# A change to a kernel

A Trainium2 kernel in raw Bass. Each change is traced through the code before it is run; then its result is given, and at the end why.

## The inputs

From the reference program:

~~~python
kernel_name = 'mk_conv_preact_d4_conv_nchw256_r4_1f32fe'
~~~

The reference program's inputs, by name, type and shape:

~~~text
x: float32 [16, 64, 16, 16]
L0_conv_pre_w: float32 [64, 64]
L0_conv_pre_b: float32 [64]
L0_conv_pre_gn_g: float32 [64]
L0_conv_pre_gn_b: float32 [64]
L0_conv_sp_w1: float32 [64, 16]
L0_conv_sp_b1: float32 [16]
L0_conv_sp_w2: float32 [16, 16]
L0_conv_sp_b2: float32 [16]
L0_conv_alpha_w: float32 [16, 24]
L0_conv_alpha_b: float32 [24]
L0_conv_mu_w: float32 [16, 24]
L0_conv_mu_b: float32 [24]
L0_conv_sigma_w: float32 [16, 24]
L0_conv_sigma_b: float32 [24]
L0_conv_mix_w: float32 [16, 24]
L0_conv_mix_b: float32 [24]
L0_conv_gate_w: float32 [16, 4]
L0_conv_gate_b: float32 [4]
L0_conv_post_w: float32 [64, 64]
L0_conv_post_b: float32 [64]
L0_conv_post_gn_g: float32 [64]
L0_conv_post_gn_b: float32 [64]
L1_conv_W_in: float32 [296, 64]
L1_conv_conv_w: float32 [160, 1, 3, 3]
L1_conv_conv_b: float32 [160]
L1_conv_dt_bias: float32 [8]
L1_conv_A_log: float32 [8]
L1_conv_D: float32 [8]
L1_conv_ln_g: float32 [128]
L1_conv_ln_b: float32 [128]
L1_conv_W_out: float32 [64, 128]
L2_conv_Wq: float32 [64, 64]
L2_conv_bq: float32 [64]
L2_conv_Wk: float32 [64, 64]
L2_conv_bk: float32 [64]
L2_conv_Wv: float32 [64, 64]
L2_conv_bv: float32 [64]
L2_conv_Wo: float32 [64, 64]
L2_conv_bo: float32 [64]
L3_conv_weight: float32 [64, 64, 3, 3]
L3_conv_bias: float32 [64]
L3_conv_off_w: float32 [18, 64, 3, 3]
L3_conv_off_b: float32 [18]
L3_conv_mask_w: float32 [9, 64, 3, 3]
L3_conv_mask_b: float32 [9]
~~~

## The kernel

This version passes the check below. Parts that the changes do not touch are left out, as marked.

~~~python
from contextlib import ExitStack
import numpy as np
import concourse.bass as bass
from concourse import mybir
F32 = mybir.dt.float32
BF16 = mybir.dt.bfloat16
ALU = mybir.AluOpType
ACT = mybir.ActivationFunctionType
AX = mybir.AxisListType
B, C, H, W = 16, 64, 16, 16
N = H * W
P = 128
NP = B // 2
# ... lines 14 to 19 left out
NH2, HD2 = 8, 8
NQ = B // 4
WEIGHED = (1, 2, 3, 5, 6, 7)
ONES_PAIR = 1.0019378662109375
def ds(start, size):
    return bass.ds(start, size)
def from_turn(n, first):
    return not isinstance(n, int) or n >= first
class Memory:
    semaphores = None
    def __init__(self, nc, name):
        self.nc, self.name, self.ctx = nc, name, ExitStack()
# ... lines 32 to 36 left out
    def sb(self, name, shape, dt=F32):
        return self.ctx.enter_context(self.nc.sbuf_tensor(f"{self.name}_{name}", shape, dt))
    def ps(self, name, shape, dt=F32):
        return self.ctx.enter_context(self.nc.psum_tensor(f"{self.name}_{name}", shape, dt))
    def sem(self, name):
        return Memory.semaphores.enter_context(self.nc.semaphore(f"{self.name}_{name}"))
# ... lines 43 to 45 left out
    def __init__(self, eng, sem, n=0):
        self.eng, self.sem, self.n = eng, sem, n
# ... lines 48 to 61 left out
        self.x_bn, self.x_stats = mem.sb("x_bn", [P, NP, 6]), mem.sem("x_stats")
class GroupNorm:
    def __init__(self, mem, signals, name, avg, mean, spread, of_x=0):
        self.signals = signals
        signals.norms += 1
        self.turn = signals.norms
        self.avg, self.mean, self.spread = avg, mean, spread
        self.of_x = of_x
        self.bn, self.mv = signals.x_bn if of_x else mem.sb(name + "_bn", [P, NP, 6]), mem.sb(name + "_mv", [P, NP, 2])
        self.d, self.sp, self.var, self.sd, self.scale, self.shift = (
            mem.sb(f"{name}_{n}", [P, NP]) for n in ("d", "sp", "var", "sd", "scale", "shift"))
    def vector(self, dve, source=None, bias=None, gamma=None, beta=None):
        on, turn = self.signals, self.turn
        step = Steps(dve, on.own, on.own_steps)
# ... lines 76 to 105 left out
    def tensor(self, pe):
        on, turn = self.signals, self.turn
# ... lines 108 to 111 left out
    def scalar(self, act):
        on, turn = self.signals, self.turn
# ... lines 114 to 138 left out
def layer0(nc, ins, signals, weights, x, avg2, stacks):
    with Memory(nc, "L0") as m:
        w_pre, w_post, avg8, same_group, w_s1, w_s2, w_par, b_par, b_s1, b_s2, vec = weights.named(
# ... lines 142 to 160 left out
        (uu_ready, e_ready, poly_ready, t_ready, t_used, norm2_ready, out_ready, added, odd_added) = m.sems(
            "uu_ready e_ready poly_ready t_ready t_used norm2_ready out_ready added odd_added")
        with nc.Block() as block:
# ... lines 164 to 179 left out
            def _(sp):
                sp.dma_start(avg2[:], ins["avg2"]).then_inc(avg_in, 16)
                for h in range(2):
                    half = slice(4 * h, 4 * h + 4)
                    sp.dma_start(x[:, half], ins["x"].rearrange("(n e) c h w -> (e c) n (h w)", e=2)[:, half]).then_inc(x_in[h], 16)
                weights.load(sp, range(4))
            @block.vector
            def _(dve):
                for p in range(NP):
                    if p % 4 == 0:
                        dve.wait_ge(x_in[p // 4], 16)
                    dve.bn_stats(signals.x_bn[:, p, :], x[:, p, :]).then_inc(signals.x_stats, 1)
                gn_x.vector(dve)
                for p in range(NP):
                    dve.tensor_scalar(xn[:, p, :], x[:, p, :], gn_x.scale[:, p:p + 1], gn_x.shift[:, p:p + 1],
                                      ALU.mult, ALU.add).then_inc(xn_ready, 1)
# ... lines 196 to 201 left out
                dve.sem_inc(norm1_ready, 1)
# ... lines 203 to 208 left out
                al, mu, sg, mx = (par[:, :, NB * k:NB * (k + 1)] for k in range(4))
# ... lines 210 to 214 left out
                dve.sem_inc(exp_in, 1)
# ... lines 216 to 227 left out
                dve.sem_inc(coef_ready, 1)
                dve.sem_inc(t_ready, 2)
# ... lines 230 to 234 left out
                with dve.Fori(0, NP // 2) as i:
                    for q in range(2):
                        k = 2 * i + q
                        dve.wait_ge(t_ready, k + 1)
                        for j in range(NB):
                            dve.tensor_scalar(poly[:, q, j, :], z[:, ds(k, 1), :], zc1[:, ds(k, 1), j], zc0[:, ds(k, 1), j],
                                              ALU.mult, ALU.add).then_inc(poly_ready, 1)
                        dve.wait_ge(poly_ready, NB * k + NB)
                        dve.wait_ge(e_ready, k + 1)
# ... lines 244 to 249 left out
                dve.sem_inc(norm2_ready, 1)
                for p in range(NP):
                    if p % 2 == 0:
                        dve.wait_ge(out_ready, p + 1)
                        dve.tensor_tensor(x[:, p, :], x[:, p, :], xn[:, p, :], ALU.add).then_inc(added, 1)
# ... lines 255 to 257 left out
                    dve.bn_stats(signals.x_bn[:, p, :], x[:, p, :]).then_inc(signals.x_stats, 1)
            @block.tensor
            def _(pe):
# ... lines 261 to 273 left out
                pe.sem_inc(t_used, 2)
# ... lines 275 to 285 left out
            def _(act):
# ... lines 287 to 293 left out
                act.activation(h1[:], s1, ACT.Gelu_apprx_tanh, scale=1.0 / N, bias=b_s1[0:32, :]).then_inc(h1_ready, 1)
# ... lines 295 to 297 left out
                act.activation(ealpha[:], alpha[:], ACT.Exp).then_inc(exp_out, 1)
                act.activation(esigma[:], sigma[:], ACT.Exp).then_inc(exp_out, 1)
                act.activation(mix[:], par[:, :, 3 * NB:4 * NB], ACT.Exp, scale=-1.0).then_inc(exp_out, 1)
                act.activation(gate[:], par[:, :, NPAR - 1], ACT.Exp, scale=-1.0).then_inc(exp_out, 1)
                act.wait_ge(exp_out, 4)
                act.activation(lnsigma[:], esigma[:], ACT.Ln, bias=1.0).then_inc(exp_out, 1)
                with act.Fori(0, NP // 4) as i:
                    for turn in range(4):
                        k, q = 4 * i + turn, turn % 2
                        act.wait_ge(t_ready, k + 1)
                        for j in range(NB):
                            act.activation(uu[:, q, j, :], z[:, ds(k, 1), :], ACT.Square, scale=inv[:, ds(k, 1), j],
                                           bias=minus_mu[:, ds(k, 1), j]).then_inc(uu_ready, 1)
                        act.wait_ge(uu_ready, NB * (k + 1))
                        act.activation(ex[:, q], uu[:, q], ACT.Exp, scale=-1.0).then_inc(e_ready, 1)
# ... lines 313 to 321 left out
def send_stack(eng, e, xpad_ready, stack_in, xpad, stack):
    for g in range(NQ):
        eng.wait_ge(xpad_ready, 2 * g + 2)
        src = xpad[:, 2 * g:2 * g + 2, :]
        dst = stack[:, 4 * g:4 * g + 4, :].rearrange("p (n e) s -> p n e s", e=2)
        eng.dma_start(dst[0:C, :, e, :], src[C * e:C * e + C]).then_inc(stack_in[g], 16)
        eng.dma_start(dst[C:P, :, e, 0:(HP - 1) * WP], src[C * e:C * e + C, :, WP:HP * WP]).then_inc(stack_in[g], 16)
# ... lines 329 to 333 left out
class Stacks:
    def __init__(self, m):
        self.k_st, self.q_st = m.sb("k_st", [P, NQ, 4, 2, 2, N], BF16), m.sb("q_st", [P, NQ, 4, 2, 2, N], BF16)
        self.filled = m.sem("filled")
    def fill_q(self, pool, g):
        pool.memset(self.q_st[:, g].rearrange("p a b c n -> p (a b c n)").bitcast(F32), 0.0).then_inc(self.filled, 1)
    def fill_k(self, pool, g):
        pool.memset(self.k_st[:, g].rearrange("p a b c n -> p (a b c n)").bitcast(F32), ONES_PAIR).then_inc(self.filled, 1)
def layer1(nc, ins, signals, weights, x, avg2):
    with Memory(nc, "L1") as m:
        w_in, cw, w_z, w_dt, w_out, w_out2, ident, center, ones, quarter, vec = weights.named(
# ... lines 345 to 355 left out
        gn = GroupNorm(m, signals, "gn", avg2, k_ps[:, 0, 0:NP], bc_ps[:], of_x=2)
# ... lines 357 to 364 left out
        with nc.Block() as block:
# ... lines 366 to 375 left out
            def _(dve):
                gn.vector(dve)
                dve.wait_ge(edge_ready, 3)
                for p in range(NP):
                    dst = xpad[:, p, :].rearrange("p (r c) -> p r c", c=WP)[:, 1:1 + H, 1:1 + W]
                    dve.tensor_scalar(dst, x[:, p, :].rearrange("p (r c) -> p r c", c=W), gn.scale[:, p:p + 1], gn.shift[:, p:p + 1],
                                      ALU.mult, ALU.add).then_inc(xpad_ready, 1)
                weights.wait(dve, 1)
                dve.tensor_tensor(w_tap[:], cw[:], w_in[:, :].unsqueeze(1).broadcast_to([P, 6, DI + 32]), ALU.mult).then_inc(tap_ready, 1)
                dve.tensor_scalar(w_g[:], w_out[:], vec[:, 3:4], None, ALU.mult).then_inc(g_ready, 1)
# ... lines 386 to 392 left out
                dve.sem_inc(dt_v, 1)
# ... lines 394 to 396 left out
                dve.sem_inc(dt_v, 1)
# ... lines 398 to 402 left out
                dve.sem_inc(y_ready, 2)
                dve.sem_inc(o_copied, 2)
# ... lines 405 to 410 left out
                def add(q):
                    x_quad = x[:, ds(2 * q, 2), :]
                    dve.scalar_tensor_tensor(out=x_quad, in0=sd[:], scalar=b_out[:], in1=x_quad, op0=ALU.add, op1=ALU.add).then_inc(added, 1)
                    dve.wait_ge(added, q + 1)
                    for h in range(2):
                        dve.bn_stats(signals.x_bn[:, ds(2 * q + h, 1), :].rearrange("p i s -> p (i s)"),
                                     x[:, ds(2 * q + h, 1), :].rearrange("p i s -> p (i s)")).then_inc(signals.x_stats, 1)
                def quad(q, first=False, last=False):
                    dve.tensor_copy(b_t[:, :, :, DS1:2 * DS1].rearrange("p h j k -> p (h j) k"),
                                    bt_all[:, ds(q, 1)].rearrange("p q h j k -> p (q h j) k")).then_inc(bt_copied, 1)
# ... lines 421 to 430 left out
                    for h in range(2):
                        dve.scalar_tensor_tensor(out=y[:, 2 * h:2 * h + 2, :], in0=xs[:, 2 * h:2 * h + 2, :], scalar=vec[:, 2:3],
                                                 in1=t_y[:, 2 * h:2 * h + 2, :], op0=ALU.mult, op1=ALU.add).then_inc(y_own, 1)
# ... lines 434 to 440 left out
                    dve.wait_ge(o_ready, q + 1)
# ... lines 442 to 445 left out
                    dve.tensor_scalar(var[:], t_y[:, 0:2, :], EPS, None, ALU.add).then_inc(o_copied, 1)
# ... lines 447 to 455 left out
            def _(act):
# ... lines 457 to 460 left out
                act.activation(a_exp[:], vec[:, 6:7], ACT.Exp).then_inc(act_own, 1)
                act.wait_ge(dt_v, 1)
                act.activation(dt_e[:], dt_e[:], ACT.Exp).then_inc(dt_exp, 1)
# ... lines 464 to 467 left out
                act.activation(bc[:], z_ps[:], ACT.Silu, bias=vec[:, 1:2]).then_inc(bc_ready, 1)
# ... lines 469 to 471 left out
                def quad(q, first):
                    act.wait_ge(conv_ready, 2 * q + 1)
                    act.wait_ge(y_ready, 2 * q + 2)
                    act.activation(xs[:], xs_ps[:], ACT.Silu, bias=vec[:, 0:1]).then_inc(acts_ready, 1)
# ... lines 476 to 484 left out
                act.wait_ge(added, NQ - 1)
                deviation(NQ - 1)
            @block.tensor
            def _(pe):
                gn.tensor(pe)
# ... lines 490 to 492 left out
                pe.matmul(k_ps[:, 0, C:C + 1], w_out2[:], vec[:, 4:5], start=True, stop=True).then_inc(cen_ps, 1)
                def conv_xs(q, start, stop):
                    for k in range(start, stop):
                        if k < 6:
                            h, g = divmod(k, 3)
                            pe.matmul(xs_ps[:, 2 * h:2 * h + 2, :], w_tap[:, g, 0:DI], tap(stack, 4 * q + 2 * h, g, 2),
                                      start=(g == 0), stop=False)
                        else:
                            g, e = 3 + (k - 6) // 2, k % 2
                            for h in range(2):
                                rows = slice(C * h, C * h + C)
# ... lines 504 to 507 left out
                def conv_bc(q):
                    for g in range(6):
                        rows = slice(0, P if g < 3 else C)
# ... lines 511 to 514 left out
                def proj_z(q):
                    for h in range(2):
                        rows = slice(C * h, C * h + C)
# ... lines 518 to 520 left out
                def quad(q, more):
                    pe.wait_ge(o_copied, 2 * q + 2)
                    pe.wait_ge(acts_ready, 2 * q + 1)
                    for h in range(2):
                        for j in range(4):
                            mm = pe.transpose(t_ps[:, h, j, :], xs[:, j, h * P:(h + 1) * P], ident[:])
# ... lines 527 to 538 left out
                    for j in range(4):
                        mm = pe.matmul(t_y[:, j, :], kv[:, j, :], bc[:, ds(q, 1), :], start=True, stop=True)
# ... lines 541 to 549 left out
                    mm.then_inc(o_ready, 1)
# ... lines 551 to 559 left out
                for g in range(NQ):
# ... lines 561 to 570 left out
                for g in range(NQ):
                    for h in range(2):
                        mm = pe.transpose(t_ps[:, g // 2, 2 * (g % 2) + h, :], da[:, g, h * P:(h + 1) * P], ident[:])
                mm.then_inc(da_tps, 1)
                pe.wait_ge(cen_ready, 2)
                pe.wait_ge(bc_ready, 1)
                for g in range(NQ):
                    for h in range(2):
                        mm = pe.transpose(z_ps[:, g, h * P:(h + 1) * P], bc[:, g, h * P:(h + 1) * P], ident[:])
                mm.then_inc(bt_ready, 1)
                pe.wait_ge(y_ready, 2)
                proj_z(0)
                for q in range(NQ - 1):
                    quad(q, True)
                quad(NQ - 1, False)
def layer2(nc, ins, signals, weights, x, avg2, stacks):
# ... lines 587 to 592 stand in the diff
        parts = m.sb("parts", [P, 4, 2, 3, 2 * N], BF16)
        k_st, q_st = stacks.k_st, stacks.q_st
        v_all, v_x = m.sb("v_all", [P, NP, 2, 2, C]), m.sb("v_x", [P, 2, 2, NH2, 32])
        e = m.sb("e", [P, 8, 2 * N])
# ... lines 597 to 605 stand in the diff
        stored = m.sems(" ".join(f"stored_{s}{g}" for g in range(NQ) for s in "qk"))
        stacked = m.sems("stacked0 stacked1 stacked2 stacked3")
        (max_ps, max_read, mx_turned, m_read, m_hi, m_ready, m_stacked, s_ready, e_ready, ev_done, ctx_ready, ctx_turned, ctx_normed, ctx_back,
         ctx_copied, o_ready, o_added, v_x_ready, norm_own, passed) = m.sems(
            "max_ps max_read mx_turned m_read m_hi m_ready m_stacked s_ready e_ready ev_done ctx_ready ctx_turned ctx_normed ctx_back "
            "ctx_copied o_ready o_added v_x_ready norm_own passed")
        def load_stacks(eng, g, s):
            eng.wait_ge(stacks.filled, 2 * g + 2)
            eng.wait_ge(stored[2 * g + s], 32)
            for slot, part in enumerate(((0, 0, 0, 1, 1, 2), (0, 1, 2, 0, 1, 0))[s]):
                src = scratch[s][g, part].rearrange("e d p b n -> (e d) (p b n)")
                dst = (q_st, k_st)[s][slot:P:SLOTS, g]
                eng.dma_start(dst.rearrange("r p b n s -> r (p b n s)"), src).then_inc(stacked[g], 16)
        with nc.Block() as block:
            @block.sync
            def _(sp):
                sp.sem_inc(m_stacked, 128)
# ... lines 623 to 628 left out
                def send_maxima(i, j):
                    n, b = 4 * i + j, j % 2
                    sp.wait_ge(m_ready, n + 1)
                    sp.sem_inc(passed, 1)
                    for h in range(2):
                        for t in range(2):
                            row = C * h + SLOTS * t + TOP
                            dst = q_st[row:row + 1, ds(i, 1), :, b, j // 2, :].rearrange("t i p s -> t (i p) s")
                            sp.dma_start(dst, m_parts[4 * h:4 * h + 4, b, t, :]).then_inc(m_stacked, 16)
                    sp.wait_ge(m_stacked, 64 * n + 192)
                    sp.sem_inc(passed, 1)
# ... lines 640 to 653 left out
                with sp.Fori(1, NQ) as i:
                    for j in range(4):
                        send_maxima(i, j)
            @block.gpsimd
            def _(pool):
                pool.memset(v_x[:], 0.0).then_inc(pool_own, 1)
                pool.wait_ge(pool_own, 1)
                pool.memset(v_x[:, :, :, :, HD2:HD2 + 1], 1.0).then_inc(pool_own, 1)
                for g in range(NQ):
                    for s in range(2):
                        pool.wait_ge(mid_ready, 2 * g + s + 1)
                        pool.tensor_tensor(parts[:, g, s, 2], rest[:, g % 2, s], parts[:, g, s, 1], ALU.subtract).then_inc(parts_ready, 1)
                pool.wait_ge(pool_own, 2)
# ... lines 667 to 673 stand in the diff
                    pool.wait_ge(m_stacked, 64 * n + 64)
                    pool.tensor_copy(m_parts[:, b, 0], m_neg[:, b]).then_inc(m_hi, 1)
                    pool.wait_ge(m_hi, n + 1)
                    pool.tensor_tensor(m_parts[:, b, 1], m_neg[:, b], m_parts[:, b, 0], ALU.subtract).then_inc(m_ready, 1)
            @block.vector
            def _(dve):
                gn.vector(dve)
                for p in range(NP):
                    dve.tensor_scalar(xn[:, p, :], x[:, p, :], gn.scale[:, p:p + 1], gn.shift[:, p:p + 1],
                                      ALU.mult, ALU.add).then_inc(xn_ready, 1)
                step = Steps(dve, own)
                for g in range(NQ):
                    for s in range(2):
                        dve.wait_ge(hi_ready, 2 * g + s + 1)
                        if g > 1:
                            dve.wait_ge(parts_ready, 2 * g + s - 3)
                        step(dve.tensor_tensor(rest[:, g % 2, s], full[:, g % 2, s], parts[:, g, s, 0], ALU.subtract))
                        dve.tensor_copy(parts[:, g, s, 1], rest[:, g % 2, s]).then_inc(mid_ready, 1)
                for h in range(2):
                    dve.wait_ge(v_ps_ready, h + 1)
# ... lines 694 to 709 stand in the diff
                    for q in range(2):
# ... lines 711 to 734 stand in the diff
                weights.wait(act, 2)
                for g in range(NQ):
                    for s, src, ready in ((0, ring[:, g], q_ps_ready), (1, k_bank(g), k_ps_ready)):
                        act.wait_ge(ready, g + 1)
                        if g > 1:
                            act.wait_ge(mid_ready, 2 * g + s - 3)
                        act.activation(full[:, g % 2, s], src, ACT.Identity, bias=vec[:, s:s + 1]).then_inc(full_ready, 1)
                        act.wait_ge(full_ready, 2 * g + s + 1)
                        act.activation(parts[:, g, s, 0], src, ACT.Identity, bias=vec[:, s:s + 1]).then_inc(hi_ready, 1)
# ... lines 744 to 773 stand in the diff
                weights.wait(pe, 2)
                for g in range(NQ):
                    pe.wait_ge(xn_ready, 2 * g + 2)
                    pe.matmul(ring[:, g], w_q[:], xn[:, 2 * g:2 * g + 2, :], start=True, stop=True).then_inc(q_ps_ready, 1)
                    pe.matmul(k_bank(g), w_k[:], xn[:, 2 * g:2 * g + 2, :], start=True, stop=True).then_inc(k_ps_ready, 1)
                for h in range(2):
                    pe.wait_ge(hi_ready, 4 * h + 4)
                    for p in range(4 * h, 4 * h + 4):
                        for t in range(2):
# ... lines 783 to 868 stand in the diff
    TW = KK * C // 3
    CH = 4
    THIRD = TN // 3
    with Memory(nc, "L3") as m:
        w_off, w_all, sel_f, grid, w_grid, vec = weights.named("w_off w_all sel grid w_grid l3_vec")
        sel = m.sb("sel", [P, 3, P], BF16)
        xpad, stack = m.sb("xpad", [P, NP, HP * WP]), m.sb("stack", [P, B, HP * WP])
        off, sig = m.sb("off", [P, NQ, N]), m.sb("sig", [P, NQ, N])
        hat, mask = m.sb("hat", [P, TN]), m.sb("mask", [C, TN])
        rest, parts = m.sb("rest", [P, 2, THIRD]), m.sb("parts", [P, 3, TN], BF16)
        hats = m.sb("hats", [P, 2, 2, TN], BF16)
        xn, t_sb = m.sb("xn", [P, 2, N]), m.sb("t_sb", [P, 2, 2, 2 * KK * C])
        cols, s = m.sb("cols", [P, 2, 2 * N]), m.sb("s", [P, 2, 2, 2 * N])
        row_ps, col_ps, acc = m.ps("row_ps", [P, 2, 2, 2 * N]), m.ps("col_ps", [P, 2, 2 * N]), m.ps("acc", [P, 2, 2 * N])
        off_ps = lambda g: row_ps[:, g // 2, g % 2, 0:N]
        gn = GroupNorm(m, signals, "gn", avg2, acc[:, 0, 0:NP], acc[:, 1, 0:NP], of_x=4)
        off_dram = nc.dram_tensor("L3_offsets", (B, 3 * KK, N), F32, kind="Internal").ap()
# ... lines 886 to 892 left out
        (xn_ready, row_ready, col_ready, col_read, s_ready, s_used, added, first_ready, first_read) = m.sems(
            "xn_ready row_ready col_ready col_read s_ready s_used added first_ready first_read")
        def hat_split(eng):
            def weigh_hat(c, j):
                cut = slice(THIRD * j, THIRD * j + THIRD)
                eng.wait_ge(hat_ready, 3 * c + j + 1)
                eng.wait_ge(mask_in[j], 16 * c + 16)
                eng.tensor_tensor(hat[0:C, cut], hat[0:C, cut], mask[:, cut], ALU.mult).then_inc(masked, 1)
            def take_rest(c, j):
                cut = slice(THIRD * j, THIRD * j + THIRD)
                if from_turn(3 * c + j, 2):
                    eng.wait_ge(parts_ready, 3 * c + j - 1)
                eng.wait_ge(hi_ready, 3 * c + j + 1)
                eng.tensor_tensor(rest[:, j % 2], hat[:, cut], parts[:, 0, cut], ALU.subtract).then_inc(rest_ready, 1)
            def take_last(c, j):
                cut = slice(THIRD * j, THIRD * j + THIRD)
                eng.wait_ge(mid_ready, 3 * c + j + 1)
                eng.tensor_tensor(parts[:, 2, cut], rest[:, j % 2], parts[:, 1, cut], ALU.subtract).then_inc(parts_ready, 1)
            return ((weigh_hat, 0), (weigh_hat, 1), (take_rest, 0), (weigh_hat, 2), (take_rest, 1), (take_last, 0),
                    (take_rest, 2), (take_last, 1), (take_last, 2))
        with nc.Block() as block:
            @block.sync
            def _(sp):
# ... lines 916 to 924 left out
                def load_positions(c, j):
                    taps = slice(KK * j // 3, KK * (j + 1) // 3)
                    for k in range(2):
                        src = off_dram[ds(CH * c, CH), KK * k:KK * k + KK][:, taps].rearrange("u r n -> u (r n)").unsqueeze(0).broadcast_to([H, CH, THIRD])
                        sp.dma_start(hat[C * k:C * k + C, THIRD * j:THIRD * j + THIRD], src).then_inc(hat_in[j], 16)
                def load_masks(c, j):
                    taps = slice(KK * j // 3, KK * (j + 1) // 3)
                    src = off_dram[ds(CH * c, CH), 2 * KK:][:, taps].rearrange("u r n -> u (r n)").unsqueeze(0).broadcast_to([H, CH, THIRD])
# ... lines 933 to 948 left out
                store_offsets(slice(0, 1))
                sp.wait_ge(off_ready, 2)
                store_masks(slice(0, 1))
# ... lines 952 to 958 left out
                sp.wait_ge(off_ready, 2 * NQ)
                store_offsets(slice(1, NQ))
                store_masks(slice(1, NQ))
# ... lines 962 to 969 left out
                with sp.Fori(0, B // CH - 2) as i:
# ... lines 971 to 979 left out
            def _(dve):
                gn.vector(dve)
                dve.wait_ge(edge_ready, 2)
                for p in range(NP):
                    dst = xpad[:, p, :].rearrange("p (r c) -> p r c", c=WP)[:, 1:1 + H, 1:1 + W]
                    dve.tensor_scalar(dst, x[:, p, :].rearrange("p (r c) -> p r c", c=W), gn.scale[:, p:p + 1], gn.shift[:, p:p + 1],
                                      ALU.mult, ALU.add).then_inc(xpad_ready, 1)
                weights.wait(dve, 3)
                dve.tensor_copy(sel[:], sel_f[:]).then_inc(sel_ready, 1)
                def norm(n, b):
                    dve.tensor_scalar(xn[:, b, :], x[:, ds(n, 1), :], gn.scale[:, ds(n, 1)], gn.shift[:, ds(n, 1)], ALU.mult, ALU.add).then_inc(xn_ready, 1)
                norm(0, 0)
                norm(1, 1)
                def take_first_image(b, w, k):
                    dve.wait_ge(first_ready, w + 1)
                    dve.tensor_copy(t_sb[:, b, k // 3, ds(k % 3 * TW, TW)], acc[:, b, N:N + TW]).then_inc(first_read, 1)
# ... lines 996 to 999 left out
                dve.sem_inc(s_ready, 2)
                dve.sem_inc(added, 2)
                def sample(n, b, t, c):
# ... lines 1003 to 1006 left out
                    dve.tensor_tensor(s[:, q], row_ps[:, q], cols[:, q:q + 1].broadcast_to([P, 2, 2 * N]), ALU.mult).then_inc(s_ready, 1)
                def pair(n, b, more, _):
# ... lines 1009 to 1019 left out
                    dve.scalar_tensor_tensor(out=x[:, ds(n, 1), :], in0=acc[:, b, 0:N], scalar=vec[:, 2:3], in1=x[:, ds(n, 1), :],
                                             op0=ALU.add, op1=ALU.add).then_inc(added, 1)
# ... lines 1022 to 1024 left out
            def _(act):
# ... lines 1026 to 1029 left out
                for g in range(NQ):
                    act.wait_ge(off_conv, g + 1)
                    act.activation(off[:, g], off_ps(g), ACT.Identity, bias=vec[:, 0:1]).then_inc(off_ready, 1)
                    act.activation(sig[:, g], off_ps(g), ACT.Sigmoid, bias=vec[:, 0:1]).then_inc(off_ready, 1)
                def make_hat(c, j):
                    cut = slice(THIRD * j, THIRD * j + THIRD)
                    act.wait_ge(hat_in[j], 32 * c + 32)
                    act.activation(hat[:, cut], hat[:, cut], ACT.Abs, bias=vec[:, 1:2]).then_inc(dist_ready, 1)
                    act.wait_ge(dist_ready, 3 * c + j + 1)
                    act.activation(hat[:, cut], hat[:, cut], ACT.Relu, bias=1.0, scale=-1.0).then_inc(hat_ready, 1)
                def take_first(c, j):
# ... lines 1041 to 1045 left out
                    act.activation(parts[:, 0, cut], hat[:, cut], ACT.Copy).then_inc(hi_ready, 1)
                def take_second(c, j):
                    cut = slice(THIRD * j, THIRD * j + THIRD)
                    act.wait_ge(rest_ready, 3 * c + j + 1)
                    act.activation(parts[:, 1, cut], rest[:, j % 2], ACT.Copy).then_inc(mid_ready, 1)
                def take_cols(v, c, q, r):
                    act.wait_ge(col_ready, c + 1)
                    act.wait_ge(s_ready, v + 1)
                    act.activation(cols[:, q], col_ps[:, r], ACT.Copy).then_inc(col_read, 1)
                def take_t(b, c, k, r):
                    act.wait_ge(col_ready, c + 1)
                    act.activation(t_sb[:, b, k // 3, ds(KK * C + k % 3 * TW, TW)], col_ps[:, r, 0:TW], ACT.Copy).then_inc(col_read, 1)
# ... lines 1058 to 1080 left out
            def _(pe):
# ... lines 1082 to 1091 left out
                pe.sem_inc(s_used, 2)
# ... lines 1093 to 1102 left out
                def spread(v, b, t, c, r):
                    q = (b + t) % 2
                    rows, columns = (hats[C * k:C * k + 3 * H, b, :, t * N:(t + 1) * N] for k in range(2))
                    pe.wait_ge(s_ready, v + 1)
# ... lines 1107 to 1111 left out
                def samples(n, b, t):
                    u, q = KK * n + t, (b + t) % 2
                    pe.wait_ge(s_ready, u + 3)
# ... lines 1115 to 1126 left out
                pe.wait_ge(off_ready, 2 * NQ)
# ... lines 1128 to 1155 left out
def program(nc, ins, out, layers=4):
    Memory.semaphores = ExitStack()
    with Memory.semaphores, Memory(nc, "all") as m:
        x, avg2 = m.sb("x", [P, NP, N]), m.sb("avg2", [P, P])
        x_out = m.sem("x_out")
        signals = NormSignals(m)
# ... lines 1162 to 1255 left out
~~~

## The check

Each version is built for the chip and then run in the instruction-level simulator with its race detector on. The run must end, and the outputs must be finite and agree with the reference within bounds. A version can fail by a data race, a semaphore race, a deadlock, NaN or inf, wrong values, a read of memory that it has not written, or a refusal by the build. The simulator fills memory that was never written with NaN and refuses most reads of bytes that still belong to an earlier tile.

## Change 1, to the kernel above

~~~diff
--- before.py
+++ after.py
@@ -587,6 +587,9 @@
     SLOTS = 8
     TOP = 6
     LOADS = 6 + 6
+    LAG = 17
+    ROWS = range(-LAG, 8 * (B + 2))
+    image_of = lambda c: 0 <= c < B
     with Memory(nc, "L2") as m:
         w_q, w_k, w_v, ident, w_o, b_v, vec = weights.named("w_q w_k w_v ident w_o b_v l2_vec")
         xn = m.sb("xn", [P, NP, N])
@@ -597,9 +600,10 @@
         full, rest = (e[:, 4 * k:4 * k + 4].rearrange("p (g s) n -> p g s n", s=2) for k in range(2))
         mx, m_neg, m_parts = m.sb("mx", [P, 2, 2, 8]), m.sb("m_neg", [8, 2, N]), m.sb("m_parts", [8, 2, 2, N], BF16)
         ctx, ctx_r, ctx_n, ctx_c = m.sb("ctx", [P, 2, 2, N]), m.sb("ctx_r", [P, 16]), m.sb("ctx_n", [P, 2, 2, 4 * HD2]), m.sb("ctx_c", [P, P])
-        ring, ctx_ps, a_ps, m_ps = m.ps("ring", [P, 4, 2 * N]), m.ps("ctx_ps", [P, 2, 2 * N]), m.ps("a_ps", [P, 2 * N]), m.ps("m_ps", [P, 2 * N])
-        k_bank = lambda g: [ctx_ps[:, 0], ctx_ps[:, 1], a_ps[:], m_ps[:]][g]
-        gn = GroupNorm(m, signals, "gn", avg2, a_ps[:, 0:NP], m_ps[:, 0:NP], of_x=3)
+        ring, ctx_ps, a_ps = m.ps("ring", [P, 6, 2 * N]), m.ps("ctx_ps", [P, 2 * N]), m.ps("a_ps", [P, 2 * N])
+        m_ps = a_ps[0:8, N:2 * N]
+        k_bank = lambda g: [ring[:, 4], ring[:, 5], ctx_ps[:], a_ps[:]][g]
+        gn = GroupNorm(m, signals, "gn", avg2, a_ps[:, 0:NP], ctx_ps[:, 0:NP], of_x=3)
         scratch = [nc.dram_tensor(f"L2_{n}_parts", (NQ, 3, 2, HD2, 4, 2, 2 * N), BF16, kind="Internal").ap() for n in "qk"]
         (own, xn_ready, q_ps_ready, k_ps_ready, full_ready, hi_ready, mid_ready, parts_ready, v_ps_ready, v_all_ready,
          pool_own) = m.sems("own xn_ready q_ps_ready k_ps_ready full_ready hi_ready mid_ready parts_ready v_ps_ready v_all_ready pool_own")
@@ -667,7 +671,8 @@
                 pool.wait_ge(v_all_ready, 2)
                 for n in range(B):
                     i, b = divmod(n, 2)
-                    pool.wait_ge(ev_done, 2 * n + 2)
+                    if n > 1:
+                        pool.wait_ge(ev_done, 2 * n - 2)
                     pool.tensor_copy(v_x[:, b, :, :, 0:HD2],
                                      v_all[:, i, :, b, :].rearrange("p t (h d) -> p t h d", d=HD2)).then_inc(v_x_ready, 1)
                     pool.wait_ge(m_read, n + 1)
@@ -694,16 +699,17 @@
                     dve.tensor_tensor(v_all[:, 4 * h:4 * h + 4].rearrange("p n t e c -> p (n t) (e c)"),
                                       ring[:, 2 * h:2 * h + 2].rearrange("p a (t c) -> p (a t) c", c=P),
                                       b_v[:, :].unsqueeze(1).broadcast_to([P, 8, P]), ALU.add).then_inc(v_all_ready, 1)
-                dve.sem_inc(max_read, 2)
-                dve.sem_inc(o_added, 1)
-                def largest(n, b, k):
-                    if k == 0:
-                        dve.wait_ge(mx_turned, n + 1)
-                    dve.wait_ge(max_ps, 8 * n + k + 1)
+                def largest(step):
+                    n, k = divmod(step, 8)
+                    if k == 0 and n > 1:
+                        dve.wait_ge(mx_turned, n - 1)
+                    dve.wait_ge(max_ps, step + 1)
                     head = 4 * (k % 2) + k // 2
-                    dve.tensor_reduce(mx[:, b, :, head], ring[:, k % 2].rearrange("p (q s) -> p q s", q=2), AX.X, ALU.max).then_inc(max_read, 1)
+                    dve.tensor_reduce(mx[:, n % 2, :, head], ring[:, step % 3].rearrange("p (q s) -> p q s", q=2), AX.X, ALU.max).then_inc(max_read, 1)
                 def normalize(n):
-                    dve.wait_ge(ctx_turned, n + 3)
+                    dve.wait_ge(ctx_turned, n + 1)
+                    if n:
+                        dve.wait_ge(ctx_back, n)
                     cols = a_ps[:, :].rearrange("p (g q j k) -> p (g q) j k", g=2, q=2, j=4)
                     dve.reciprocal(ctx_r[:].rearrange("p (a j) -> p a j", j=4), cols[:, :, :, HD2]).then_inc(norm_own, 1)
                     dve.wait_ge(norm_own, n + 1)
@@ -711,24 +717,23 @@
                         dve.tensor_tensor(ctx_n[:, q].rearrange("p g (j d) -> p g j d", d=HD2), cols[:, q::2, :, 0:HD2],
                                                  ctx_r[:].rearrange("p (g q j) -> p g q j", g=2, q=2)[:, :, q, :].unsqueeze(3).broadcast_to([P, 2, 4, HD2]),
                                                  ALU.mult).then_inc(ctx_normed, 1)
-                def add(n, i, b):
+                def add(n):
+                    i, b = divmod(n, 2)
                     half = slice(C * b, C * b + C)
                     dve.wait_ge(o_ready, n + 1)
-                    dve.scalar_tensor_tensor(out=x[half, ds(i, 1), :], in0=a_ps[half, N:2 * N], scalar=vec[half, 2:3], in1=x[half, ds(i, 1), :],
+                    dve.scalar_tensor_tensor(out=x[half, i, :], in0=a_ps[half, N:2 * N], scalar=vec[half, 2:3], in1=x[half, i, :],
                                              op0=ALU.add, op1=ALU.add).then_inc(o_added, 1)
                     if b == 1:
-                        dve.wait_ge(o_added, n + 2)
-                        dve.bn_stats(signals.x_bn[:, ds(i, 1), :].rearrange("p i s -> p (i s)"), x[:, ds(i, 1), :].rearrange("p i s -> p (i s)")).then_inc(signals.x_stats, 1)
-                def turn(g, j, A, S, D):
-                    n, i, b = 4 * g + j, 2 * g + j // 2, j % 2
-                    for k in range(8):
-                        if A:
-                            largest(n, b, k)
-                        if k == 3 and D:
-                            normalize(n - 3)
-                        if k == 7 and D:
-                            add(n - 3, i - 2 + b, 1 - b)
-                turns(dve, turn)
+                        dve.wait_ge(o_added, n + 1)
+                        dve.bn_stats(signals.x_bn[:, i, :], x[:, i, :]).then_inc(signals.x_stats, 1)
+                for v in ROWS:
+                    c, k = divmod(v, 8)
+                    if v + LAG < 8 * B:
+                        largest(v + LAG)
+                    if k == 3 and image_of(c - 2):
+                        add(c - 2)
+                    if k == 5 and image_of(c - 1):
+                        normalize(c - 1)
             @block.scalar
             def _(act):
                 gn.scalar(act)
@@ -744,30 +749,37 @@
                 for g in range(2):
                     load_stacks(act, g, 1)
                 act.wait_ge(parts_ready, 2 * NQ)
-                act.sem_inc(e_ready, 2)
-                act.sem_inc(ctx_ready, 2)
-                def turn(g, j, A, S, D):
-                    n, b = 4 * g + j, j % 2
-                    c = n - 2
-                    for k in range(8):
-                        if A:
-                            act.wait_ge(s_ready, 8 * c + k + 1)
-                            if k in (0, 4):
-                                act.wait_ge(ev_done, 2 * c + 3 + k // 4)
-                            act.activation(e[:, k], ring[:, 3 - k % 2], ACT.Exp, scale=HD2 ** -0.5).then_inc(e_ready, 1)
-                        if k == 1 and S:
-                            act.wait_ge(mx_turned, n + 2)
-                            if from_turn(n, 3):
-                                act.wait_ge(m_ready, n - 2)
-                            act.activation(m_neg[:, 1 - b], m_ps[0:8, 0:N], ACT.Copy, scale=-1.0).then_inc(m_read, 1)
-                        if k == 6 and D:
-                            act.wait_ge(ctx_back, n - 2)
-                            act.activation(ctx_c[:], a_ps[:, 0:P], ACT.Copy).then_inc(ctx_copied, 1)
-                        if k == 1 and D:
-                            act.wait_ge(ev_done, 2 * (c - 1) + 6)
-                            act.wait_ge(ctx_turned, c)
-                            act.activation(ctx[:, 1 - b], ctx_ps[:, 1 - b], ACT.Copy).then_inc(ctx_ready, 1)
-                turns(act, turn, lag=2)
+                def exponents(v):
+                    c, k = divmod(v, 8)
+                    act.wait_ge(s_ready, v + 1)
+                    if k % 4 == 0 and c:
+                        act.wait_ge(ev_done, 2 * c - 1 + k // 4)
+                    act.activation(e[:, k], ring[:, 3 + v % 3], ACT.Exp, scale=HD2 ** -0.5).then_inc(e_ready, 1)
+                def take_maxima(n):
+                    act.wait_ge(mx_turned, n + 1)
+                    if n > 1:
+                        act.wait_ge(m_ready, n - 1)
+                    act.activation(m_neg[:, n % 2], m_ps, ACT.Copy, scale=-1.0).then_inc(m_read, 1)
+                def take_turned(c):
+                    act.wait_ge(ctx_back, c + 1)
+                    if c:
+                        act.wait_ge(o_ready, c)
+                    act.activation(ctx_c[:], a_ps[:, 0:P], ACT.Copy).then_inc(ctx_copied, 1)
+                def take_context(c):
+                    act.wait_ge(ev_done, 2 * c + 2)
+                    if c > 1:
+                        act.wait_ge(ctx_turned, c - 1)
+                    act.activation(ctx[:, c % 2].rearrange("p g n -> p (g n)"), ctx_ps[:], ACT.Copy).then_inc(ctx_ready, 1)
+                for v in ROWS:
+                    c, k = divmod(v, 8)
+                    if 0 <= v < 8 * B:
+                        exponents(v)
+                    if k == 0 and image_of(c + 1):
+                        take_maxima(c + 1)
+                    if k == 1 and image_of(c - 2):
+                        take_turned(c - 2)
+                    if k == 2 and image_of(c - 1):
+                        take_context(c - 1)
             @block.tensor
             def _(pe):
                 gn.tensor(pe)
@@ -783,86 +795,92 @@
                             mm = pe.matmul(ring[:, p // 2, (2 * (p % 2) + t) * P:(2 * (p % 2) + t + 1) * P], xn[:, p, t * P:(t + 1) * P], w_v[:],
                                            start=True, stop=True)
                     mm.then_inc(v_ps_ready, 1)
-                pe.sem_inc(mx_turned, 2)
-                pe.sem_inc(ev_done, 4)
-                pe.sem_inc(ctx_turned, 2)
                 pe.wait_ge(v_all_ready, 2)
                 pe.wait_ge(hi_ready, 2 * NQ)
                 def rows_of(st, n, h, p):
                     g, j = divmod(n, 4)
                     return st[C * h:C * h + C, g, p, j % 2, j // 2, :]
-                def largest(n, k):
+                def largest(step):
+                    n, k = divmod(step, 8)
                     h, p = k % 2, k // 2
-                    pe.wait_ge(max_read, 8 * n + k + 1)
+                    if step % 32 == 0:
+                        pe.wait_ge(stacked[step // 32], LOADS * 16)
+                    if step > 2:
+                        pe.wait_ge(max_read, step - 2)
                     for q in range(2):
-                        mm = pe.matmul(ring[:, h, q * N:(q + 1) * N], rows_of(q_st, n, h, p)[:, q * P:(q + 1) * P], rows_of(k_st, n, h, p),
+                        mm = pe.matmul(ring[:, step % 3, q * N:(q + 1) * N], rows_of(q_st, n, h, p)[:, q * P:(q + 1) * P], rows_of(k_st, n, h, p),
                                        start=True, stop=True)
                     mm.then_inc(max_ps, 1)
-                def scores(c, k):
-                    h, p = 1 - k % 2, k // 2
+                def scores(v):
+                    c, k = divmod(v, 8)
+                    h, p = k % 2, k // 2
                     if k == 0:
                         pe.wait_ge(m_stacked, 64 * c + 192)
-                    pe.wait_ge(e_ready, 8 * c + k + 1)
+                    if v > 2:
+                        pe.wait_ge(e_ready, v - 2)
                     for t in range(2):
-                        mm = pe.matmul(ring[:, 2 + h, t * N:(t + 1) * N], rows_of(k_st, c, h, p)[:, t * P:(t + 1) * P], rows_of(q_st, c, h, p),
+                        mm = pe.matmul(ring[:, 3 + v % 3, t * N:(t + 1) * N], rows_of(k_st, c, h, p)[:, t * P:(t + 1) * P], rows_of(q_st, c, h, p),
                                        start=True, stop=True)
                     mm.then_inc(s_ready, 1)
-                def context(c, b, g):
-                    pe.wait_ge(e_ready, 8 * c + 4 * g + 6)
-                    pe.wait_ge(v_x_ready, c + 1)
+                def turn_maxima(n):
+                    pe.wait_ge(max_read, 8 * n + 8)
+                    if n > 2:
+                        pe.wait_ge(ctx_normed, 2 * (n - 3) + 2)
+                    elif n:
+                        pe.wait_ge(m_read, n)
+                    for q in range(2):
+                        mm = pe.transpose(m_ps[:, q * P:(q + 1) * P], mx[:, n % 2, q, :], ident[:])
+                    mm.then_inc(mx_turned, 1)
+                def context(c, g, t):
+                    if t == 0:
+                        pe.wait_ge(e_ready, 8 * c + 4 * g + 4)
+                        pe.wait_ge(v_x_ready, c + 1)
+                        if c:
+                            pe.wait_ge(ctx_ready, c)
+                    for j in range(4):
+                        mm = pe.matmul(ctx_ps[32 * j:32 * j + 32, g * N:(g + 1) * N], v_x[:, c % 2, t, 4 * g + j, :],
+                                       e[:, 4 * g + j, t * N:(t + 1) * N], start=(t == 0), stop=(t == 1))
+                    if t == 1:
+                        mm.then_inc(ev_done, 1)
+                def turn_context(c):
                     pe.wait_ge(ctx_ready, c + 1)
-                    for t in range(2):
-                        for j in range(4):
-                            mm = pe.matmul(ctx_ps[32 * j:32 * j + 32, b, g * N:(g + 1) * N], v_x[:, b, t, 4 * g + j, :],
-                                           e[:, 4 * g + 2 * (j // 2) + 1 - j % 2, t * N:(t + 1) * N], start=(t == 0), stop=(t == 1))
-                    mm.then_inc(ev_done, 1)
-                def turn(n, A, S, D):
-                    b = n % 2
-                    if n % 4 == 0 and A:
-                        pe.wait_ge(stacked[n // 4], LOADS * 16)
-                    scored = 2 <= n < B + 2
-                    for k in range(8):
-                        if A:
-                            largest(n, k)
-                        if scored:
-                            scores(n - 2, k)
-                        if k == 0 and S:
-                            if n >= 2:
-                                pe.wait_ge(m_read, n - 1)
-                            pe.wait_ge(max_read, 8 * n + 2)
-                            for q in range(2):
-                                mm = pe.transpose(m_ps[0:8, q * P:(q + 1) * P], mx[:, 1 - b, q, :], ident[:])
-                            mm.then_inc(mx_turned, 1)
-                        if k == 1 and D:
-                            context(n - 3, 1 - b, 1)
-                        if k == 3 and D:
-                            pe.wait_ge(ctx_ready, n)
-                            pe.wait_ge(o_added, n - 2)
-                            for four in range(2):
-                                for q in range(2):
-                                    mm = pe.transpose(a_ps[:, (2 * four + q) * P:(2 * four + q + 1) * P], ctx[:, 1 - b, four, q * P:(q + 1) * P], ident[:])
-                            mm.then_inc(ctx_turned, 1)
-                        if k == 5 and D:
-                            pe.wait_ge(ctx_normed, 2 * (n - 3) + 2)
-                            pe.transpose(a_ps[:, 0:P], ctx_n[:].rearrange("p q g c -> p (q g c)"), ident[:]).then_inc(ctx_back, 1)
-                        if k == 5 and scored:
-                            context(n - 2, b, 0)
-                        if k == 7 and D:
-                            pe.wait_ge(ctx_copied, n - 2)
-                            half = slice(C * (1 - b), C * (1 - b) + C)
-                            for q in range(2):
-                                mm = pe.matmul(a_ps[half, N + q * P:N + (q + 1) * P], w_o[:, q, :], ctx_c[:], start=True, stop=True)
-                            mm.then_inc(o_ready, 1)
-                for n in range(B + 3):
-                    turn(n, n < B, 1 <= n <= B, n >= 3)
-def turns(eng, turn, lag=0):
-    for n in range(4):
-        turn(0, n, n >= lag, n >= 1, n >= 3)
-    with eng.Fori(1, NQ) as g:
-        for j in range(4):
-            turn(g, j, True, True, True)
-    for j in range(3):
-        turn(NQ, j, j < lag, j == 0, True)
+                    if c:
+                        pe.wait_ge(o_added, c)
+                    if image_of(c + 2):
+                        pe.wait_ge(m_read, c + 3)
+                    for four in range(2):
+                        for q in range(2):
+                            mm = pe.transpose(a_ps[:, (2 * four + q) * P:(2 * four + q + 1) * P], ctx[:, c % 2, four, q * P:(q + 1) * P], ident[:])
+                    mm.then_inc(ctx_turned, 1)
+                def turn_back(c):
+                    pe.wait_ge(ctx_normed, 2 * c + 2)
+                    pe.transpose(a_ps[:, 0:P], ctx_n[:].rearrange("p q g c -> p (q g c)"), ident[:]).then_inc(ctx_back, 1)
+                def project(c):
+                    pe.wait_ge(ctx_copied, c + 1)
+                    if image_of(c + 3):
+                        pe.wait_ge(m_read, c + 4)
+                    half = slice(C * (c % 2), C * (c % 2) + C)
+                    for q in range(2):
+                        mm = pe.matmul(a_ps[half, N + q * P:N + (q + 1) * P], w_o[:, q, :], ctx_c[:], start=True, stop=True)
+                    mm.then_inc(o_ready, 1)
+                for v in ROWS:
+                    c, k = divmod(v, 8)
+                    if v + LAG < 8 * B:
+                        largest(v + LAG)
+                    if 0 <= v < 8 * B:
+                        scores(v)
+                    if k == 0 and image_of(c - 2):
+                        turn_back(c - 2)
+                    if k == 0 and image_of(c + 1):
+                        turn_maxima(c + 1)
+                    if k in (1, 2) and image_of(c - 1):
+                        context(c - 1, 1, k - 1)
+                    if k == 3 and image_of(c - 2):
+                        project(c - 2)
+                    if k == 5 and image_of(c - 1):
+                        turn_context(c - 1)
+                    if k in (6, 7) and image_of(c):
+                        context(c, 0, k - 6)
 def layer3(nc, ins, signals, weights, x, avg2):
     KK = 9
     TN = KK * N
~~~

### Trace

Step 1. The hunks in order.
- Constants: adds `LAG = 17`, `ROWS = range(-17, 144)`, `image_of`.
- PSUM: `ring` goes from 4 to 6 banks, `ctx_ps` from 2 to 1, and `m_ps` becomes `a_ps[0:8, N:2 * N]`; `k_bank` and `gn` are remapped.
- Pool: the `ev_done` wait is rebased.
- Vector: the initial `sem_inc` of `max_read` and `o_added` go; `largest` uses `ring[:, step % 3]`; `normalize` and `add` are rebased; the loop is unrolled over `ROWS`.
- Scalar: the initial `e_ready` and `ctx_ready` increments go; four helpers are scheduled by row.
- Tensor: the initial `mx_turned`, `ev_done` and `ctx_turned` increments go; a new row schedule; `turns` is deleted.

Step 2. Space and names. Banks are 6 + 1 + 1 = 8, against 4 + 2 + 1 + 1 = 8 before. Each `[P, 2 * N]` F32 entry is 2 KiB, one bank. `turns` has no remaining printed caller; its arguments fit layer 2 only, and parts of layer 3 are left out. `from_turn` stays defined.

Step 3. Prologue. `gn` uses `a_ps` and `ctx_ps`, which are also `k_bank(3)` and `k_bank(2)`. PE writes them after `xn_ready` 8 and 6, which follow the norm. Before the main loop PE waits `v_all_ready` 2 and `hi_ready` 8, so every q, k and v read of all eight banks has finished. ACT waits `parts_ready` 8 before overwriting `e`, which aliases `full` and `rest`; that count also follows the DVE reads of `full`.

Step 4. Maxima ring. PE step 3 waits `max_read` 1, so bank 0 is free; step 127 waits 125, which covers step 124 in the same bank. DVE waits `max_ps` at step + 1. Is `mx[:, n % 2]` overwritten early? At n = 2 DVE waits `mx_turned` 1, which is image 0 turned; at n = 15 it waits 14, which is image 13. `turn_maxima(n)` waits `max_read` 8n + 8. Steps 0 and 3 use different row tiles on one bank, but the `max_read` wait separates them.

Step 5. Scores. `scores(v)` writes bank 3 + v % 3 after `e_ready` v - 2, which is exponent v - 3 done. `exponents` reads the same index. The first scores wait `m_stacked` 192: the initial 128 plus image 0's four DMAs of 16. SP waits for its own full count after each image, so later images cannot fill an earlier count.

Step 6. Is the head order still right? Formerly k held h = 1 - k % 2, and context read `e[:, 4 * g + 2 * (j // 2) + 1 - j % 2]`. That gives h = j % 2 and p = 2g + j // 2. The new `scores` has h = k % 2 with `e[:, 4 * g + j]`: the same h and p, paired with `v_x` head 4g + j.

Step 7. `e` and `v_x` reuse. `ev_done` reaches 2c + 1 after (c, g = 0) at row (c, 7), and 2c + 2 after (c, 1) at row (c + 1, 2). Exponents k = 0 wait 2c - 1, which is (c - 1, 0); k = 4 waits 2c, which is (c - 1, 1). Both guard exactly the four slots that follow. Pool at n = 2 waits 2, so context 0 has finished with `v_x` half 0; at n = 15 it waits 28, which is context 13.

Step 8. The single `ctx_ps` bank. `context(c, ...)` waits `ctx_ready` c before t = 0, so ACT has copied c - 1. `take_context(c)` waits `ev_done` 2c + 2. Its target `ctx[:, c % 2]` is guarded by `ctx_turned` c - 1, which is c - 2 turned. Accumulation: g = 0 runs t = 0 then t = 1 before g = 1 starts, so no second open group clears its bits. The PSUM page's rule, that `first_mm` clears the bank and quadrant bits without clearing data, leaves g = 0's finished columns intact.

Step 9. The shared `a_ps` bank is the main suspicion. In row c PE issues `turn_back(c-2)`, `turn_maxima(c+1)`, `project(c-2)`, `turn_context(c-1)`. The PSUM page says different engines collide by bank and quadrant, even at different addresses.

Can ACT's `take_turned(c-2)` read columns 0:P while PE writes `turn_maxima(c+1)`? `ctx_back` alone would allow it. But ACT's queue has `take_maxima(c+1)` at k = 0, which waits `mx_turned` c + 2, ahead of `take_turned` at k = 1. The page says ScalarE is strict FIFO, so the turn is complete first. In the last rows, where `take_maxima` is absent, `turn_maxima` is absent under the same condition.

Step 10. The other `a_ps` pairs. `turn_back(c-2)` waits `ctx_normed` 2c - 2, so both normalizing reads are done. `turn_maxima(3)` waits `ctx_normed` 2; n = 1 and 2 wait `m_read` 1 and 2; n = 0 has only the prologue before it. `project(c-2)` waits `ctx_copied` c - 1 and `m_read` c + 2, both ACT reads of that row. `turn_context(c-1)` waits `o_added` c - 1 and `m_read` c + 2. At row 1, `turn_context(0)` waits `m_read` 3. At row 16, `turn_context(15)` waits `o_added` 15 and needs no maxima wait, as image 17 does not exist. DVE's `add` and `normalize` fall between these writes, and ACT's next read waits for a later PE turn.

Step 11. Do small buffers hold? `ctx_n`: `normalize(n)` waits `ctx_back` n. `ctx_c`: `take_turned(c)` waits `o_ready` c. `m_neg`: n = 2 waits `m_ready` 1. `bn_stats` waits `o_added` n + 1, which covers both halves of x.

Step 12. Deadlock, first rows. At v = -8 PE has issued steps 0 to 9; `turn_maxima(0)` needs `max_read` 8, and DVE has no earlier block. ACT's `take_maxima(0)` follows, then pool and SP, then `scores(0)` at v = 0. DVE at v = -1 wants `mx_turned` 1, already issued.

In a middle row c: DVE at k = 3 waits for project, which waits ACT k = 1, which waits PE k = 0. DVE at k = 5 waits PE's `turn_context` at k = 5, which waits ACT k = 2, which waits `ev_done` from PE k = 2. Every edge goes to the same or an earlier row position. `turn_maxima(c+1)` wants step 8c + 15, which DVE reaches at row (c - 1, 6).

Step 13. `stacked[1]` is wanted at step 32, v = 15, with maxima through image 2 already turned. Before, PE turn 4 began with that same set. `stacked[2]` at v = 47 has maxima through 6, as before. SP's remaining order is left out, but pool for image 2 needs `ev_done` 2 from row (1, 2), earlier than (1, 7). The lead does not demand more than it did.

Step 14. End: `ROWS` stops at v = 143, row 17, k = 7. Image 15's `turn_back`, `take_turned`, `project` and `add` all fall in row 17, and `normalize(15)` in row 16. Negative v gives divmod(-17, 8) = (-3, 7), and `image_of` excludes it.

Step 15. No fault was found. The riskiest new access is `m_ps` inside `a_ps`; the ACT order of `act.wait_ge(mx_turned, n + 1)` ahead of `take_turned`, with `pe.wait_ge(m_read, c + 4)` in `project`, closes it. The residual risk is in left-out lines. The forecast is a pass.

Verdict before the run: it passes the check (chance of passing: 88 in 100).

### Result

The version passed the check. It also gave the right result on a Trainium2 chip.

## Why change 1 passed

A near version failed with a data race:

~~~text
PsumBankConflict: PSUM bank conflict (core 0): Activation READ(L2_a_ps) and the earlier PE WRITE(L2_a_ps) both use PSUM bank 7, partitions 0-31, and nothing orders them: the earlier instruction is PE instruction #566 and engine Activation is only synchronized with PE instructions through #565.
Prior Instruction I-3188 :  PE Matmult wait:S[L2_ctx_normed]>=2 out=[dt.float32@L2_a_ps_set:[[512, 128], [1, 128]]] in=[dt.float32@all_ident_set:[[128, 128], [1, 128]], dt.float32@L2_ctx_n_set:[[128, 128], [1, 128]]] start_tensor_calc=True stop_tensor_calc=True is_transpose=True tile_size=(128, 128) tile_position=(0, 0)  update:S[L2_ctx_back]++1
[cut]
~~~

From that version to this one:

~~~diff
--- before.py
+++ after.py
@@ -870,8 +870,8 @@
                     if 0 <= v < 8 * B:
                         scores(v)
+                    if k == 0 and image_of(c - 2):
+                        turn_back(c - 2)
                     if k == 0 and image_of(c + 1):
                         turn_maxima(c + 1)
-                    if k == 0 and image_of(c - 2):
-                        turn_back(c - 2)
                     if k in (1, 2) and image_of(c - 1):
                         context(c - 1, 1, k - 1)
~~~

The risk lies in `a_ps`, one bank that now also holds `m_ps = a_ps[0:8, N:2 * N]`. In row c, ACT's `take_maxima(c+1)` reads it, and its only wait on PE is `act.wait_ge(mx_turned, n + 1)`, while PE's `turn_back(c-2)` writes columns `0:P` of the same bank on all partitions.

Here PE issues `turn_back` before `turn_maxima`. The TensorE page says matmuls complete in program order, so the `mx_turned` increment also covers `turn_back`. Then `take_turned` waits `ctx_back`, and it stands behind `take_maxima` on ACT's FIFO queue. PE's next writes, `project` and `turn_context`, wait for ACT's reads: `ctx_copied` c - 1 and `m_read` c + 2, then `m_read` c + 2 again.

The near version put `turn_back` after `turn_maxima`. Its message names that write: `ctx_normed` >= 2 and `ctx_back` belong to `turn_back(0)`, in row 2. ACT was synchronized only through #565, the last transpose of `turn_maxima(3)`, which stands just before `turn_back(0)` in that order. The reader is cut, but the printed waits leave only `take_maxima(3)`: the earlier maxima reads finished before `turn_context(0)`, which waits `m_read` 3, and `take_turned(0)` waits for `ctx_back`.

The deciding rule is the PSUM page's: two engines on one bank and quadrant collide even at different addresses. The message agrees (bank 7, partitions 0-31).

The trace in hindsight. The forecast was right. Steps 9 and 10 decided it. Step 9 states the PE order of row c correctly and closes `take_turned(c-2)` against `turn_maxima(c+1)`. It never asks about `take_maxima(c+1)` against `turn_back(c-2)`, the pair that failed in the near version; the order it lists closes that pair, but the step does not say so. Step 15 claims too much: the two orderings that it says close the access to `m_ps` stand unchanged in the near version, which raced, so `turn_back` ahead of `turn_maxima` is needed as well. Step 13 rested on SP's left-out lines, as it admits. The result settles in the simulator that doubt, the deadlock of the new row schedule and the head order; the chip run gave the right result too.

To carry over. When separate PSUM tiles are merged into one bank, check for each reader on another engine that its wait also covers every PE write to that bank and quadrant issued around the awaited one, including writes to other columns, unless that write itself waits for the read.
